# A change to a kernel

A Trainium2 kernel in raw Bass. Each change is traced through the code before it is run; then its result is given, and at the end why.

## The inputs

From the reference program:

~~~python
kernel_name = 'mk_recurrent_d2_jaxref_r4_3d0aa8'
~~~

The reference program's inputs, by name, type and shape:

~~~text
L0_attn_x: float32 [4, 2048, 256]
L0_attn_Ws: float32 [16, 256]
L0_attn_bs: float32 [16]
L0_attn_Wi: float32 [16, 256]
L0_attn_bi: float32 [16]
L0_attn_Wo: float32 [256, 16]
L0_attn_bo: float32 [256]
L0_attn_Wg: float32 [256, 256]
L0_attn_bg: float32 [256]
L0_attn_ln_w: float32 [256]
L0_attn_ln_b: float32 [256]
L0_attn_A: float32 [16, 16]
L0_ffn_Win: float32 [256, 64]
L0_ffn_bin_: float32 [64]
L0_ffn_W1: float32 [64, 16]
L0_ffn_b1: float32 [64, 16]
L0_ffn_W2: float32 [64, 16]
L0_ffn_b2: float32 [64]
L0_ffn_Wout: float32 [64, 256]
L0_ffn_bout: float32 [256]
L1_attn_Wq: float32 [256, 256]
L1_attn_bq: float32 [256]
L1_attn_Wk: float32 [256, 256]
L1_attn_bk: float32 [256]
L1_attn_Wv: float32 [256, 256]
L1_attn_bv: float32 [256]
L1_ffn_wg: float32 [256, 8]
L1_ffn_w1: float32 [8, 256, 1024]
L1_ffn_b1: float32 [8, 1024]
L1_ffn_w2: float32 [8, 1024, 256]
L1_ffn_b2: float32 [8, 256]
~~~

## The kernel

This version passes the check below. Parts that the changes do not touch are left out, as marked.

~~~python
from contextlib import ExitStack
import concourse.bass as bass
from concourse import mybir
P = 128
B, S, D = 4, 2048, 256
KD = D // P
N = B * S
NT = S // P
M, INNER = 64, 16
NR = INNER // 2
NS = 16
GRP = 32
L = 32
NCH = S // L
CPT = P // L
BANK = 512
# ... lines 17 to 41 left out
def constants():
# ... lines 43 to 49 left out
    c[NS::GRP, C_SAT] = SAT
# ... lines 51 to 55 left out
def program(nc, args):
# ... lines 57 to 62 left out
    with stack:
        def sb(name, shape, dt=F32, at=stack):
            return at.enter_context(nc.sbuf_tensor(name, shape, dt))
        v.sem = lambda name: stack.enter_context(nc.semaphore(name))
        v.cst = sb("cst", [P, C_ALL])
        v.ident = v.cst[:, C_ID:C_ID + P]
        v.ones = v.cst[:, C_ONE:C_ONE + P]
        v.iota = v.cst[:, C_IOTA:C_IOTA + P]
        v.prod_st = sb("prod_st", [P, NT, B * D])
        v.x_st = sb("x_st", [P, NT, B * D])
        v.logit_st = sb("logit_st", [P, B, NT, E])
        v.b1t = sb("b1t", [P, (E + 1) * HT])
        front = stack.enter_context(ExitStack())
        v.wqkv = sb("wqkv", [P, KD, 3 * D], at=front)
        v.bqkv = sb("bqkv", [P, 3, D], at=front)
        v.wgr = sb("wgr", [P, KD, E], at=front)
        v.wo_pad = sb("wo_pad", [P, B, D], at=front)
        v.h_st = sb("h_st", [P, L, NCH], at=front)
        early = stack.enter_context(ExitStack())
        v.wu = sb("wu", [P, KD, P], at=early)
        v.u_bias = sb("u_bias", [P, 1], at=early)
        v.wgate = sb("wgate", [P, KD, D], at=early)
        v.bgate = sb("bgate", [P, D], at=early)
        v.win2 = sb("win2", [P, KD, P], at=early)
        v.bin2 = sb("bin2", [P, 1], at=early)
# ... lines 88 to 93 stand in the diff
        v.u_st = sb("u_st", [P, L, NCH], at=early)
        prepare(nc, v)
        mix(nc, v)
        recur(nc, v)
        early.close()
        attend(nc, v)
        front.close()
        with ExitStack() as back:
            v.idx = sb("idx", [P, E * CAP // P + 2 * BLK], I32, at=back)
            v.dst = sb("dst", [P, E * CAP // P + 2 * BLK], I32, at=back)
            v.gate = sb("gate", [P, E * CAP // P + 2 * BLK], at=back)
            route(nc, v)
            experts(nc, v)
        combine(nc, v)
def prepare(nc, v):
    ident, cst = v.ident, v.cst
    with ExitStack() as c:
        def sb(name, shape, dt=F32):
            return c.enter_context(nc.sbuf_tensor(name, shape, dt))
        def psum(name, shape):
            return c.enter_context(nc.psum_tensor(name, shape, F32))
        sem = v.sem
        rs = sb("p_rs", [P, D])
        ri = sb("p_ri", [P, D])
        ra = sb("p_ra", [P, P])
        woc = sb("p_woc", [P, KD, NS + 1])
        wop = sb("p_wop", [P, KD, P])
# ... lines 121 to 129 stand in the diff
        lnwb = sb("p_lnwb", [P, 2, KD])
        lnb_b = sb("p_lnb_b", [P, KD, P])
        bsi = sb("p_bsi", [P, 2])
        b1r = sb("p_b1r", [E * HT, P])
        wu_raw = sb("p_wu_raw", [P, KD, P])
        zero = sb("p_zero", [P, 8 * D])
        ps = [psum(f"p_ps{n}", [P, BANK]) for n in range(8)]
        cleared = sem("p_cleared")
        loaded = sem("p_loaded")
        tables = sem("p_tables")
        zeroed = sem("p_zeroed")
        chain = sem("p_chain")
        turned = sem("p_turned")
        taken = sem("p_taken")
        loads = []
        def load(dst, src):
            loads.append((dst, src))
        load(cst[:, :], v.consts)
        for g in range(B):
            r = slice(GRP * g, GRP * g + NS)
            load(rs[r, :], v.Ws)
            load(ri[r, :], v.Wi)
            load(ra[r, GRP * g:GRP * g + NS], v.A)
            load(bsi[r, 0:1], v.bs.unsqueeze(1))
            load(bsi[r, 1:2], v.bi.unsqueeze(1))
        for k in range(KD):
            load(woc[:, k, 0:NS], v.Wo[k * P:(k + 1) * P, :])
            load(woc[:, k, NS:NS + 1], v.bo[k * P:(k + 1) * P].unsqueeze(1))
            load(lnwb[:, 0, k:k + 1], v.ln_w[k * P:(k + 1) * P].unsqueeze(1))
            load(lnwb[:, 1, k:k + 1], v.ln_b[k * P:(k + 1) * P].unsqueeze(1))
# ... lines 160 to 163 left out
        for j in range(2):
            r = slice(M * j, M * j + M)
            load(v.w1c[r, :], v.W1[:, NR * j:NR * j + NR])
            load(b1c[r, :], v.b1[:, NR * j:NR * j + NR])
            load(w2c[r, :], v.W2[:, NR * j:NR * j + NR])
            load(v.bin2[r, :], v.bin_.unsqueeze(1))
        load(b2f[:, :], v.b2.unsqueeze(1))
        load(v.woa[0:M, :], v.Wout)
        load(v.woa[M:M + 1, :], v.bout.unsqueeze(0))
        load(v.bgate[:, :], v.bg.partition_broadcast(P))
# ... lines 174 to 177 left out
        with nc.Block() as block:
# ... lines 179 to 184 left out
            def _(sp):
                sp.wait_ge(cleared, NCLEAR)
                for dst, src in loads:
                    sp.dma_start(dst, src).then_inc(loaded, 16)
                sp.wait_ge(loaded, 16 * len(loads))
            @block.scalar
            def _(act):
                act.wait_ge(cleared, NCLEAR)
                for b in range(B):
                    act.dma_start(v.x_st[:, :, b * D:(b + 1) * D],
# ... lines 195 to 202 left out
            def _(pe):
                pe.wait_ge(loaded, 16 * len(loads))
                for n, m in enumerate((1, 2, 3, 0)):
                    for kd in range(KD):
                        if n >= 2:
                            pe.wait_ge(taken, 2 * (n - 2) + kd + 1)
                        for ke in range(KD):
                            last = pe.transpose(ps[2 * (n % 2) + kd][:, ke * P:(ke + 1) * P],
                                                big[:, m, ke, kd * P:(kd + 1) * P], ident)
                        last.then_inc(turned, 1)
                pe.wait_ge(chain, 1)
                for k in range(KD):
                    last = pe.transpose(ps[4][:, k * P:(k + 1) * P], rs[:, k * P:(k + 1) * P], ident)
                last.then_inc(turned, 1)
                pe.transpose(ps[5][:, 0:P], ra[:, :], ident).then_inc(turned, 1)
                pe.wait_ge(chain, 2)
                for k in range(KD):
                    last = pe.transpose(ps[6][:, k * P:(k + 1) * P], wop[:, k, :], ident)
                last.then_inc(turned, 1)
                pe.transpose(ps[7][:, 0:E * HT], b1r[:, :], ident[0:E * HT, 0:E * HT]).then_inc(turned, 1)
# ... lines 223 to 228 left out
                for k in range(KD):
                    last = pe.matmul(ps[1][:, 0:D], lnb_b[:, k, :], v.wgate[:, k, :],
                                     start=(k == 0), stop=(k == KD - 1))
                last.then_inc(turned, 1)
                pe.matmul(ps[2][0:M, 0:1], sel[:, :], wbs[:, :], start=True, stop=True).then_inc(turned, 1)
            @block.vector
            def _(dve):
                dve.wait_ge(cleared, NCLEAR)
                dve.wait_ge(loaded, 16 * len(loads))
                dve.tensor_tensor(rs[:, :], rs[:, :], ri[:, :], ALU.add).then_inc(chain, 1)
# ... lines 239 to 245 left out
                for g in range(B):
                    last = dve.tensor_scalar(wop[:, :, GRP * g:GRP * g + NS + 1], woc[:, :, :], 0.5, None, ALU.mult)
                last.then_inc(chain, 1)
                linked(dve.tensor_tensor(sel[:, :], ident[:, 0:M], ident[:, M:2 * M], ALU.add))
                for r in range(NR):
                    dve.tensor_scalar(v.dsum[:, r, :], sel[:, :], w2c[:, r:r + 1], None, ALU.mult)
                linked(dve.tensor_tensor(wb[:, :], w2c[:, :], b1c[:, :], ALU.mult))
                linked(dve.tensor_reduce(wbs[:, :], wb[:, :], AX.X, ALU.add))
                dve.tensor_scalar(v.nb1c[:, :], b1c[:, :], -1.0, None, ALU.mult)
                for j in range(2):
                    dve.tensor_copy(v.win2[:, :, j * M:(j + 1) * M], win[:, :, :])
# ... lines 257 to 259 left out
                for n in range(4):
                    for kd in range(KD):
                        dve.wait_ge(turned, 2 * n + kd + 1)
                        src = ps[2 * (n % 2) + kd][:, 0:D]
                        if n == 3:
                            ins = dve.tensor_copy(v.wgate[:, kd, :], src)
                        else:
                            ins = dve.tensor_scalar(v.wqkv[:, kd, n * D:(n + 1) * D], src,
# ... lines 268 to 270 left out
                for k in range(KD):
                    dve.tensor_copy(wu_raw[:, k, :], ps[4][:, k * P:(k + 1) * P])
                    last = dve.tensor_scalar(v.wu[:, k, :], ps[4][:, k * P:(k + 1) * P], lnwb[:, 0, k:k + 1],
# ... lines 274 to 279 left out
                for g in range(B):
                    r = slice(GRP * g, GRP * g + GRP)
# ... lines 282 to 286 left out
                linked(dve.scalar_tensor_tensor(v.u_bias[:, :], ps[0][:, 0:1], bsi[:, 0:1], bsi[:, 1:2],
                                                ALU.add, ALU.add))
                linked(dve.tensor_tensor(v.u_bias[:, :], v.u_bias[:, :], cst[:, C_SAT:C_SAT + 1], ALU.add))
                dve.wait_ge(turned, 14)
                dve.tensor_tensor(v.bgate[:, :], v.bgate[:, :], ps[1][:, 0:D], ALU.add)
                for k in range(KD):
                    dve.tensor_scalar(v.wgate[:, k, :], v.wgate[:, k, :], lnwb[:, 0, k:k + 1], None, ALU.mult)
                dve.wait_ge(turned, 15)
                linked(dve.tensor_tensor(v.gconst[:, :], ps[2][0:M, 0:1], b2f[:, :], ALU.add))
def pairs(eng, body):
    with eng.Fori(0, NT // 2 - 1) as i:
        for u in range(2):
            body(i, u, True, True)
    for u in range(2):
        body(NT // 2 - 1, u, u == 0, False)
def tiles(eng, body):
    with eng.Fori(0, NT // 2 - 2) as i:
        for u in range(2):
            body(i, u, 4)
    for i in (NT // 2 - 2, NT // 2 - 1):
        for u in range(2):
            body(i, u, NT - 1 - 2 * i - u)
def mix(nc, v):
    ident = v.ident
    with ExitStack() as c:
        def sb(name, shape, dt=F32):
            return c.enter_context(nc.sbuf_tensor(name, shape, dt))
# ... lines 314 to 332 stand in the diff
        pT = psum("a_pT", [P, KD, BANK])
        pS = psum("a_pS", [P, BANK])
        pGU = psum("a_pGU", [P, BANK])
        pG = psum("a_pG", [P, B, D])
        pZ = psum("a_pZ", [P, B, D])
        passed = sem("a_passed")
        open_ = sem("a_open")
        bn = sem("a_bn")
        stats = sem("a_stats")
# ... lines 342 to 348 stand in the diff
        s2_ready = sem("a_s2_ready")
        u_done = sem("a_u_done")
        u_evac = sem("a_u_evac")
        g_done = sem("a_g_done")
        y_ready = sem("a_y_ready")
        thy_ready = sem("a_thy_ready")
        hid_ready = sem("a_hid_ready")
        hid_used = sem("a_hid_used")
        gT_ready = sem("a_gT_ready")
        z_done = sem("a_z_done")
        sf_ready = sem("a_sf_ready")
        p_done = sem("a_p_done")
        xs_ready = sem("a_xs_ready")
        q_done = sem("a_q_done")
        with nc.Block() as block:
            @block.gpsimd
            def _(pool):
                for s in (q_done,):
                    pool.sem_inc(s, 1)
# ... lines 368 to 393 stand in the diff
                    pool.wait_ge(xs_ready, t + 1)
                    pool.sem_inc(passed, 1)
                    pool.tensor_tensor(v.x_st[:, t, :], v.x_st[:, t, :], xf, ALU.add).then_inc(q_done, 1)
# ... lines 397 to 403 stand in the diff
                        last = dve.bn_stats(st[:, b, :], v.x_st[:, t, b * D:(b + 1) * D])
                    last.then_inc(bn, 1)
                    dve.wait_ge(bn, t + 1)
                    dve.sem_inc(passed, 1)
                    for b in range(B):
                        last = dve.bn_aggr(mv[:, b, :], st[:, b, :])
                    last.then_inc(stats, 1)
                def normalise(t, u, reused=True):
                    dve.wait_ge(r_ready, t + 1)
                    if reused:
                        dve.wait_ge(q_done, t - 1 + 1)
                    for b in range(B):
# ... lines 416 to 426 stand in the diff
                    t = 2 * i + u
# ... lines 428 to 448 stand in the diff
                                             sf[:, :], ALU.add, ALU.mult).then_inc(p_done, 1)
                pairs(dve, body)
            @block.scalar
# ... lines 452 to 477 stand in the diff
                    act.activation(sf[:, :], pZ[:, :, :].rearrange("p b d -> p (b d)"), ACT.Silu).then_inc(sf_ready, 1)
# ... lines 479 to 530 stand in the diff
        sem = v.sem
        ends = c.enter_context(nc.sbuf_tensor("r_ends", [P, NCH], F32))
        diff = c.enter_context(nc.sbuf_tensor("r_diff", [P, NCH], F32))
        differs = c.enter_context(nc.sbuf_tensor("r_differs", [P, 1], F32))
        flag = c.enter_context(nc.sbuf_tensor("r_flag", [1, 1], I32))
        pr = c.enter_context(nc.psum_tensor("r_p", [P, L, NCH], F32))
        pf = c.enter_context(nc.psum_tensor("r_pf", [P, BANK], F32))
        STEPS = BANK // NCH
        summed = sem("r_summed")
        state = sem("r_state")
        saved = sem("r_saved")
        compared = sem("r_compared")
        counted = sem("r_counted")
        flagged = sem("r_flagged")
        with nc.Block() as block:
            @block.tensor
            def _(pe):
                def sweep(n, first=False):
                    pe.wait_ge(state, L * n)
                    for q in range(L // STEPS):
                        ins = pe.matmul(pr[:, q * STEPS:(q + 1) * STEPS, :].rearrange("p l c -> p (l c)"), v.ident,
                                        v.u_st[:, q * STEPS:(q + 1) * STEPS, :].rearrange("p l c -> p (l c)"),
# ... lines 553 to 555 left out
                        elif q == 0:
                            pe.matmul(pr[:, 0, 1:NCH], v.at_blk[:, :], v.h_st[:, L - 1, 0:NCH - 1],
                                      start=False, stop=True, skip_group_check=True).then_inc(summed, 1)
                    for l in range(1, L):
                        pe.wait_ge(state, L * n + l)
# ... lines 561 to 567 left out
                again = pe.value_load(flag[0:1, 0:1], min_val=0, max_val=P)
                with pe.If(again > 0):
# ... lines 570 to 573 left out
            def _(act):
                def sweep(n):
                    for l in range(L):
                        act.wait_ge(summed, L * n + l + 1)
# ... lines 578 to 583 left out
                again = act.value_load(flag[0:1, 0:1], min_val=0, max_val=P)
                with act.If(again > 0):
# ... lines 586 to 589 left out
            def _(dve):
                dve.wait_ge(state, L)
                dve.tensor_copy(ends[:, :], v.h_st[:, L - 1, :]).then_inc(saved, 1)
                dve.wait_ge(saved, 1)
                dve.wait_ge(state, 2 * L)
                dve.tensor_tensor(diff[:, :], v.h_st[:, L - 1, :], ends[:, :], ALU.not_equal).then_inc(compared, 1)
# ... lines 596 to 599 left out
def attend(nc, v):
    ident = v.ident
# ... lines 602 to 604 left out
    with ExitStack() as c:
        def sb(name, shape, dt=F32):
            return c.enter_context(nc.sbuf_tensor(name, shape, dt))
        def psum(name, shape):
            return c.enter_context(nc.psum_tensor(name, shape, F32))
        sem = v.sem
        hs = [sb(f"c_hs{n}", [P, CPT, L]) for n in range(2)]
        xn = [sb(f"c_xn{n}", [P, B, D]) for n in range(2)]
        xnT = sb("c_xnT", [P, KD, BANK])
# ... lines 614 to 625 left out
        mv = sb("c_mv", [P, B, 2])
        ta = sb("c_ta", [P, B])
        r1 = sb("c_r1", [P, B])
        mhalf = sb("c_mhalf", [P, B])
# ... lines 630 to 634 left out
        pT = psum("c_pT", [P, KD, BANK])
        pX = psum("c_pX", [P, B, D])
        pY = psum("c_pY", [P, B, D])
        pL = psum("c_pL", [P, BANK])
        passed = sem("c_passed")
# ... lines 640 to 648 left out
        rchain = sem("c_rchain")
        r_ready = sem("c_r_ready")
        xn_ready = sem("c_xn_ready")
        xn_out = [sem(f"c_xn_out{n}") for n in range(2)]
        t_done = sem("c_t_done")
        t_evac = sem("c_t_evac")
# ... lines 655 to 670 left out
        def spread(ap, n):
            return ap.unsqueeze(1).broadcast_to([P, n, ap.shape[1]])
        with nc.Block() as block:
            @block.sync
            def _(sp):
                for s in xn_out:
                    sp.sem_inc(s, 16)
                rows = v.xn3_dram.rearrange("(b t p) d -> t p b d", b=B, p=P)
                with sp.Fori(0, NT // 2) as i:
                    for u in range(2):
                        t = 2 * i + u
                        sp.wait_ge(xn_ready, t + 1)
                        sp.dma_start(rows[t], xn[u][:, :, :]).then_inc(xn_out[u], 16)
# ... lines 684 to 686 left out
            def _(pool):
                pool.sem_inc(pv_step, PV + 1)
                for n, (t, value) in enumerate(((mhalf[:, :], -0.5), (eps[:, :], EPS))):
                    pool.memset(t, value).then_inc(open_, 1)
                    pool.wait_ge(open_, n + 1)
                def scale(t):
                    pool.wait_ge(stats, t + 1)
                    pool.tensor_tensor(ta[:, :], mv[:, :, 1], eps[:, :], ALU.add).then_inc(rchain, 1)
                    pool.wait_ge(rchain, t + 1)
                    pool.tensor_tensor(r1[:, :], ta[:, :], mhalf[:, :], ALU.pow).then_inc(r_ready, 1)
                for t in range(3):
                    scale(t)
                def body(i, u, left):
# ... lines 700 to 702 left out
                    for j in range(B):
                        w = B - j
                        a = att[u][:, j, j:B, :].unsqueeze(3).broadcast_to([P, w, H, DK])
                        row = vv[u][:, j, :].rearrange("p (h d) -> p h d", d=DK).unsqueeze(1).broadcast_to([P, w, H, DK])
                        o = v.prod_st[:, t, j * D:B * D]
                        part = o if j == 0 else pv[:, 0:w, :].rearrange("p i d -> p (i d)")
                        if n:
                            pool.wait_ge(pv_step, steps_through(t - 1) + n)
                            pool.sem_inc(passed, 1)
                        pool.tensor_tensor(part.rearrange("p (i h d) -> p i h d", i=w, h=H), a, row,
                                           ALU.mult).then_inc(pv_step, 1)
                        n += 1
                        if j:
                            pool.wait_ge(pv_step, steps_through(t - 1) + n)
                            pool.sem_inc(passed, 1)
                            pool.tensor_tensor(o, o, part, ALU.add).then_inc(pv_step, 1)
# ... lines 719 to 723 left out
            def _(dve):
# ... lines 725 to 728 left out
                for n in range(1, 3):
                    dve.wait_ge(bias_ready, 2 * n - 1)
                    dve.tensor_tensor(rest[:, :], flat if n == 1 else rest[:, :], part3[:, n - 1, :],
                                      ALU.subtract).then_inc(bias_ready, 1)
# ... lines 733 to 736 left out
                for n in range(3):
                    last = dve.tensor_copy(bias3[GRP * n:GRP * n + 1, :], part3[GRP * n:GRP * n + 1, n, :])
# ... lines 739 to 742 left out
                def layer0(t):
                    dve.wait_ge(o_done, t + 1)
                    dve.tensor_tensor(v.prod_st[:, t, :], pX[:, :, :].rearrange("p b d -> p (b d)"),
                                      v.prod_st[:, t, :], ALU.mult).then_inc(op_ready, 1)
                    dve.wait_ge(op_ready, t + 1)
                    dve.tensor_tensor(v.x_st[:, t, :], v.prod_st[:, t, :], v.x_st[:, t, :], ALU.add).then_inc(x1_ready, 1)
                    dve.wait_ge(x1_ready, t + 1)
                    dve.sem_inc(passed, 1)
                    for b in range(B):
                        last = dve.bn_stats(st[:, b, :], v.x_st[:, t, b * D:(b + 1) * D])
                    last.then_inc(bn, 1)
                    dve.wait_ge(bn, t + 1)
                    dve.sem_inc(passed, 1)
                    for b in range(B):
                        last = dve.bn_aggr(mv[:, b, :], st[:, b, :])
                    last.then_inc(stats, 1)
                def normalise(t, u, stores):
                    dve.wait_ge(r_ready, t + 1)
                    dve.wait_ge(xn_out[u], 16 * stores + 16)
                    for b in range(B):
                        last = dve.tensor_scalar(xn[u][:, b, :], v.x_st[:, t, b * D:(b + 1) * D],
                                                 mv[:, b, 0:1], r1[:, b:b + 1], ALU.subtract, ALU.mult)
                    last.then_inc(xn_ready, 1)
# ... lines 766 to 768 left out
                def body(i, u, left):
# ... lines 770 to 782 left out
                    for j in range(B):
                        w = B - j
                        last = dve.tensor_reduce(
                            sc[:, j, j:B, :].rearrange("p i h -> p (i h)"),
                            qk[:, PAIR0[j]:PAIR0[j] + w, :].rearrange("p i (h d) -> p (i h) d", d=DK), AX.X, ALU.add)
# ... lines 788 to 792 left out
                    dve.tensor_tensor(ex[:, :, :, :].rearrange("p j i h -> p j (i h)"),
                                      sc[:, :, :, :].rearrange("p j i h -> p j (i h)"), spread(mx[:, :], B),
                                      ALU.subtract).then_inc(ex_in, 1)
                    dve.wait_ge(ex_out, t + 1)
                    dve.tensor_reduce(den[:, :], ex[:, :, :, :].rearrange("p j i h -> p (i h) j"), AX.X,
                                      ALU.add).then_inc(sm, 1)
                    dve.wait_ge(sm, SM * t + 4)
                    dve.tensor_scalar(den[:, :], den[:, :], 1.0, None, ALU.add).then_inc(sm, 1)
# ... lines 801 to 809 left out
            def _(act):
                for s in (l_evac, v_evac):
                    act.sem_inc(s, 1)
                def states(t, u, reused=True):
                    if reused:
                        act.wait_ge(o_done, t - 1)
                        act.sem_inc(passed, 1)
                    act.activation(hs[u][:, :, :], v.h_st[:, :, bass.ts(t, CPT)].rearrange("p l c -> p c l"),
                                   ACT.Copy).then_inc(hs_ready, 1)
                def take(dst, src, done, evac, t):
                    act.wait_ge(done, t + 1)
                    act.activation(dst[:, :, :], src[:, :, :], ACT.Copy).then_inc(evac, 1)
                def take_qk(t, u, reused=True):
                    if reused:
# ... lines 824 to 826 left out
                def take_v(t, u, reused=True):
                    if reused:
# ... lines 829 to 831 left out
                    act.sem_inc(passed, 1)
                    act.activation(v.logit_st[:, :, t, :], pL[:, 0:B * E].rearrange("p (b e) -> p b e", e=E),
                                   ACT.Copy).then_inc(l_evac, 1)
                states(0, 0, reused=False)
                states(1, 1, reused=False)
                take(xnT, pT, t_done, t_evac, 0)
                states(2, 0)
                take_qk(0, 0, reused=False)
                take_v(0, 0, reused=False)
                take(xnT, pT, t_done, t_evac, 1)
                take_qk(1, 1)
                def body(i, u, left):
# ... lines 844 to 850 left out
                    if left >= 2:
                        take(xnT, pT, t_done, t_evac, t + 2)
# ... lines 853 to 855 left out
            def _(pe):
# ... lines 857 to 864 left out
                def turn(t, u):
                    pe.wait_ge(xn_ready, t + 1)
                    for kk in range(KD):
                        for b in range(B):
                            last = pe.transpose(pT[:, kk, b * P:(b + 1) * P], xn[u][:, b, kk * P:(kk + 1) * P], ident)
                    last.then_inc(t_done, 1)
# ... lines 871 to 875 left out
                def body(i, u, left):
                    t = 2 * i + u
                    pe.wait_ge(t_evac, t + 1)
# ... lines 879 to 906 left out
def route(nc, v):
    W = NG * E
    K2 = TOPK * NG
    with ExitStack() as c:
        def sb(name, shape, dt=F32):
            return c.enter_context(nc.sbuf_tensor(name, shape, dt))
        sem = v.sem
# ... lines 914 to 919 left out
        before = sb("d_before", [P, E, K2])
# ... lines 921 to 955 left out
        with nc.Block() as block:
            @block.vector
            def _(dve):
# ... lines 959 to 966 left out
                for k in range(TOPK):
                    src = lg if k == 0 else lg2[:, :, :]
# ... lines 969 to 978 left out
                dve.tensor_tensor(dl[:, :], best[:, 1, :], best[:, 0, :], ALU.subtract).then_inc(e_in, 1)
# ... lines 980 to 1032 left out
            def _(pe):
                for s in one_used:
                    pe.sem_inc(s, 1)
# ... lines 1036 to 1049 left out
def experts(nc, v):
    with ExitStack() as c:
        def sb(name, shape, dt=F32):
            return c.enter_context(nc.sbuf_tensor(name, shape, dt))
        def psum(name, shape):
            return c.enter_context(nc.psum_tensor(name, shape, F32))
        sem = v.sem
# ... lines 1057 to 1083 left out
        pT = psum("e_pT", [P, KD, BANK])
# ... lines 1085 to 1087 left out
        passed = sem("e_passed")
# ... lines 1089 to 1104 left out
        t_done = sem("e_t_done")
# ... lines 1106 to 1123 left out
        with nc.Block() as block:
# ... lines 1125 to 1153 left out
            def _(pool):
                pool.dma_start(b2b[0], v.eb2[0].partition_broadcast(P)).then_inc(y_out[1], 16)
                def gather(n, u):
                    pool.wait_ge(icols, n + 1)
                    pool.sem_inc(passed, 1)
# ... lines 1159 to 1164 left out
                with pool.Fori(0, NGR // 2) as i:
                    for u in range(2):
                        gather(2 * i + u + 2, u)
                        pool.wait_ge(yo_ready, 2 * i + u + 1)
                        pool.sem_inc(passed, 1)
# ... lines 1170 to 1177 left out
            def _(dve):
                dve.sem_inc(h_lo_ready, 1)
                dve.sem_inc(yb_ready, 1)
                dve.sem_inc(b2_in[0], 16)
                def take_icol(n, u):
                    dve.tensor_copy(icol[u][:, :], v.idx[:, bass.ts(n, BLK)]).then_inc(icols, 1)
                def take_gcol(n, u):
                    dve.tensor_copy(dcol[u][:, :], v.dst[:, bass.ts(n, BLK)])
                    dve.tensor_copy(gcol[u][:, :], v.gate[:, bass.ts(n, BLK)]).then_inc(gcols, 1)
                def largest(e, eu):
                    dve.wait_ge(w1_in, 16 * (e + 1))
                    dve.wait_ge(w2_in, 16 * (e + 1))
                    dve.sem_inc(passed, 1)
                    dve.tensor_copy(b1c[eu][:, :], v.b1t[:, bass.ts(e, HT)]).then_inc(step, 1)
# ... lines 1192 to 1195 left out
                def largest_of_all(e):
                    dve.wait_ge(most_turned, e + 1)
                    dve.tensor_reduce(most3[:, :], pT[0:3, 0, 0:P], AX.X, ALU.max).then_inc(step, 1)
# ... lines 1199 to 1201 left out
                def scales(e, eu):
                    dve.wait_ge(most_spread, e + 1)
                    dve.sem_inc(passed, 1)
                    dve.tensor_copy(bound[:, :], pT[:, 1, 0:3]).then_inc(step, 1)
                    dve.wait_ge(step, STEPS * e + 3)
                    dve.scalar_tensor_tensor(bound[:, 2:3], bound[:, 0:1], float(D), bound[:, 2:3],
                                             ALU.mult, ALU.add).then_inc(step, 1)
                    dve.wait_ge(step, STEPS * e + 4)
                    dve.tensor_scalar(bound[:, :], bound[:, :], LEAST, None, ALU.max).then_inc(step, 1)
                    dve.wait_ge(step, STEPS * e + 5)
                    dve.tensor_scalar(power[:, :], bound[:, :].bitcast(I32), EXPONENT, None,
                                      ALU.bitwise_and).then_inc(step, 1)
                    dve.wait_ge(step, STEPS * e + 6)
                    dve.tensor_scalar(scale[eu][:, :], power[:, :], -1.0, float((127 + 127 + RANGE_LOG2) << 23),
                                      ALU.mult, ALU.add).then_inc(step, 1)
                    dve.wait_ge(step, STEPS * e + 7)
                    two = power[:, :].bitcast(F32)
                    s = scale[eu][:, :].bitcast(F32)
                    dve.tensor_scalar(h_scale[eu][:, :], two[:, 0:1], s[:, 2:3], 1.0 / (RANGE * X_SCALE),
                                      ALU.mult, ALU.mult)
                    dve.tensor_scalar(y_scale[eu][:, :], two[:, 1:2], two[:, 2:3], 1.0 / (RANGE * RANGE),
                                      ALU.mult, ALU.mult)
                    dve.tensor_scalar(b1c[eu][:, :], b1c[eu][:, :], s[:, 2:3], None, ALU.mult).then_inc(step, 1)
                    dve.wait_ge(step, STEPS * e + STEPS)
                    dve.sem_inc(scales_ready, 1)
                def lower_w1(e, eu):
                    dve.wait_ge(w1_hi_ready, e + 1)
                    dve.scalar_tensor_tensor(w1_lo[:, :, :].rearrange("p k h -> p (k h)"), raw[:, 0, :],
                                             scale[eu][:, 0:1].bitcast(F32),
                                             w1_hi[:, :, :].rearrange("p k h -> p (k h)"),
                                             ALU.mult, ALU.subtract).then_inc(w1_lo_ready, 1)
                def lower_w2(e, eu, h):
                    dve.wait_ge(w2_hi_ready, HT * e + h + 1)
                    dve.scalar_tensor_tensor(w2_lo[:, h, :], raw[:, 1, h * D:(h + 1) * D],
                                             scale[eu][:, 1:2].bitcast(F32), w2_hi[:, h, :],
                                             ALU.mult, ALU.subtract).then_inc(w2_lo_ready, 1)
                def x_lower(n):
                    dve.wait_ge(x_hi_ready, n + 1)
                    dve.sem_inc(passed, 1)
                    dve.scalar_tensor_tensor(x_lo[:, :, :], pT[:, :, :], X_SCALE, x_hi[:, :, :],
                                             ALU.mult, ALU.subtract).then_inc(x_lo_ready, 1)
# ... lines 1243 to 1250 left out
                def body(e, eu, g, n):
                    u = g % 2
                    for h in range(HT):
                        dve.wait_ge(h_ready, HT * n + h + 1 + 1)
                        if h % 2:
                            dve.sem_inc(passed, 1)
                            dve.tensor_copy(h_hi[:, h, :], h_all[1][:, :]).then_inc(odd_ready, 1)
                            dve.wait_ge(odd_ready, HT // 2 * n + h // 2 + 1)
                        dve.tensor_tensor(h_lo[:, h, :], h_all[h % 2][:, :], h_hi[:, h, :],
                                          ALU.subtract).then_inc(h_lo_ready, 1)
# ... lines 1261 to 1280 left out
                    dve.scalar_tensor_tensor(yo[u][:, :, :], pY[:, :, :], y_scale[eu][:, 0:1],
                                             b2b[eu].unsqueeze(1).broadcast_to([P, BLK, D]),
                                             ALU.mult, ALU.add).then_inc(yb_ready, 1)
# ... lines 1284 to 1290 left out
            def _(act):
                act.sem_inc(h_ready, 1)
                def upper_w1(e, eu):
                    act.wait_ge(scales_ready, e + 1)
                    act.sem_inc(passed, 1)
# ... lines 1296 to 1300 left out
                def x_upper(n):
                    act.wait_ge(t_done, n + 1)
                    act.activation(x_hi[:, :, :], pT[:, :, :], ACT.Copy, scale=X_SCALE).then_inc(x_hi_ready, 1)
# ... lines 1304 to 1321 left out
            def _(pe):
                def turn(u, uses):
                    pe.wait_ge(x_in[u], 16 * BLK * uses)
                    for k in range(KD):
                        for q in range(BLK):
                            last = pe.transpose(pT[:, k, q * P:(q + 1) * P], xg[u][:, q, k * P:(k + 1) * P], v.ident)
                    last.then_inc(t_done, 1)
                def turn_most(e):
                    pe.wait_ge(most_ready, e + 1)
                    pe.transpose(pT[0:3, 0, 0:P], most[:, :], v.ident).then_inc(most_turned, 1)
                def spread_most(e):
                    pe.wait_ge(diag_ready, e + 1)
                    pe.matmul(pT[:, 1, 0:3], v.ones[0:3, :], diag[:, :], start=True, stop=True).then_inc(most_spread, 1)
# ... lines 1335 to 1338 left out
                def body(e, eu, g, n):
                    u = g % 2
                    if g == 0:
                        pe.wait_ge(w1_lo_ready, e + 1)
                        pe.sem_inc(passed, 1)
# ... lines 1344 to 1361 left out
                    for q in range(BLK):
                        cols = slice(q * P, (q + 1) * P)
                        for h in range(HT):
                            if q == 0:
                                if g == 0:
                                    pe.wait_ge(w2_lo_ready, HT * e + h + 1)
                                    pe.sem_inc(passed, 1)
# ... lines 1369 to 1378 left out
def combine(nc, v):
    with ExitStack() as c:
        def sb(name, shape, dt=F32):
            return c.enter_context(nc.sbuf_tensor(name, shape, dt))
        sem = v.sem
# ... lines 1384 to 1392 left out
        with nc.Block() as block:
            @block.sync
            def _(sp):
                for s in o_out:
                    sp.sem_inc(s, 16)
                rows = v.y_dram.rearrange("(k b t p) d -> t k p b d", k=TOPK, b=B, p=P)
                dst = v.out.rearrange("b (t p) d -> t p b d", p=P)
# ... lines 1400 to 1404 left out
                def body(i, u, more, two_more):
                    t = 2 * i + u
                    sp.wait_ge(o_ready, t + 1)
                    sp.dma_start(dst[t], o[u][:, :].rearrange("p (b d) -> p b d", b=B)).then_inc(o_out[u], 16)
# ... lines 1409 to 1414 left out
            def _(dve):
                def add(t, u, uses):
                    dve.wait_ge(y_in[u], 32 * uses)
                    dve.tensor_tensor(ya[u][:, :], ya[u][:, :], yb[u][:, :], ALU.add).then_inc(sum_ready, 1)
                add(0, 0, 1)
                def body(i, u, more, two_more):
# ... lines 1421 to 1425 left out
                    dve.tensor_tensor(o[u][:, :], ya[u][:, :], v.prod_st[:, t, :], ALU.mult).then_inc(sg_ready, 1)
                    dve.wait_ge(sg_ready, t + 1)
                    dve.tensor_tensor(o[u][:, :], o[u][:, :], v.x_st[:, t, :], ALU.add).then_inc(o_ready, 1)
# ... lines 1429 to 1454 left out
~~~

## The check

Each version is built for the chip and then run in the instruction-level simulator with its race detector on. The run must end, and the outputs must be finite and agree with the reference within bounds. A version can fail by a data race, a semaphore race, a deadlock, NaN or inf, wrong values, a read of memory that it has not written, or a refusal by the build. The simulator fills memory that was never written with NaN and refuses most reads of bytes that still belong to an earlier tile. The race detector takes semaphore waits and drains, with what follows from them, as order. Queue order serves between TensorE's matmuls and transposes, except in the row-tile case below; on another engine it does not order a compute instruction's write after an earlier compute instruction's read, whatever the distance. It also counts as data races, when nothing orders them, two engines on one PSUM bank and 32-partition quadrant, reads included; two matmuls from different row tiles of one tiling mode into one bank and quadrant; and two Pool instructions in which different Q7 cores both read or both write the same 16 partitions, the cores being counted from each operand's start partition. A wait on an engine's compute instruction covers its earlier compute instructions. Most reads of SBUF or PSUM bytes last written under another tensor's name are refused, padding included.

## Change 1, to the kernel above

~~~diff
--- before.py
+++ after.py
@@ -88,6 +88,8 @@
         v.w1c = sb("w1c", [P, NR], at=early)
         v.nb1c = sb("nb1c", [P, NR], at=early)
         v.dsum = sb("dsum", [P, NR, M], at=early)
+        v.w2c = sb("w2c", [P, NR], at=early)
+        v.sel = sb("sel", [P, M], at=early)
         v.gconst = sb("gconst", [M, 1], at=early)
         v.woa = sb("woa", [M + 1, D], at=early)
         v.at_blk = sb("at_blk", [P, P], at=early)
@@ -121,9 +123,9 @@
         wot = sb("p_wot", [P, D])
         big = sb("p_big", [P, 4, KD, D])
         win = sb("p_win", [P, KD, M])
-        w2c = sb("p_w2c", [P, NR])
+        w2c = v.w2c
         b1c = sb("p_b1c", [P, NR])
-        sel = sb("p_sel", [P, M])
+        sel = v.sel
         wb = sb("p_wb", [P, NR])
         wbs = sb("p_wbs", [P, 1])
         b2f = sb("p_b2f", [M, 1])
@@ -314,19 +316,22 @@
         def psum(name, shape):
             return c.enter_context(nc.psum_tensor(name, shape, F32))
         sem = v.sem
-        NHID = 4
+        NPE = NR // 2
+        HR = NPE + 1
+        MERGE = 8
         xn = [sb(f"a_xn{n}", [P, B, D]) for n in range(2)]
-        x2 = sb("a_x2", [P, B, D])
         xnT = sb("a_xnT", [P, KD, BANK])
-        x2T = sb("a_x2T", [P, KD, BANK])
-        hid = [sb(f"a_hid{n}", [P, BANK]) for n in range(NHID)]
+        hid = [sb(f"a_hid{n}", [P, BANK]) for n in range(NPE)]
+        one = [sb(f"a_one{n}", [P, BANK]) for n in range(2)]
+        acc = sb("a_acc", [P, BANK])
+        us = sb("a_us", [P, P])
         s2 = sb("a_s2", [P, BANK])
         gT = sb("a_gT", [M + 1, BANK])
         sf = sb("a_sf", [P, B * D])
         st = sb("a_st", [P, B, 6])
         mv = sb("a_mv", [P, B, 2])
         r1 = sb("a_r1", [P, B])
-        r12 = sb("a_r12", [P, B])
+        again = [sb(f"a_again{n}", [P, B]) for n in range(2)]
         ta = sb("a_ta", [P, B])
         mhalf = sb("a_mhalf", [P, B])
         eps = sb("a_eps", [P, B])
@@ -342,7 +347,10 @@
         rchain = sem("a_rchain")
         r_ready = sem("a_r_ready")
         xn_ready = sem("a_xn_ready")
-        x2_ready = sem("a_x2_ready")
+        again_ready = sem("a_again_ready")
+        us_ready = sem("a_us_ready")
+        ut_done = sem("a_ut_done")
+        merge = sem("a_merge")
         t_done = sem("a_t_done")
         t_evac = sem("a_t_evac")
         s_done = sem("a_s_done")
@@ -368,26 +376,24 @@
                 for n, (t, value) in enumerate(((gT[M:M + 1, :], 1.0), (mhalf[:, :], -0.5), (eps[:, :], EPS))):
                     pool.memset(t, value).then_inc(open_, 1)
                     pool.wait_ge(open_, n + 1)
-                def scales(t):
+                def scales(t, u):
                     pool.wait_ge(stats, t + 1)
                     pool.tensor_tensor(ta[:, :], mv[:, :, 1], eps[:, :], ALU.add).then_inc(rchain, 1)
-                    pool.wait_ge(rchain, 6 * t + 1)
-                    pool.tensor_tensor(r1[:, :], ta[:, :], mhalf[:, :], ALU.pow).then_inc(rchain, 1)
-                    pool.wait_ge(rchain, 6 * t + 2)
+                    pool.wait_ge(rchain, 4 * t + 1)
+                    pool.tensor_tensor(r1[:, :], ta[:, :], mhalf[:, :], ALU.pow).then_inc(r_ready, 1)
+                    pool.wait_ge(r_ready, t + 1)
                     pool.tensor_tensor(ta[:, :], mv[:, :, 1], r1[:, :], ALU.mult).then_inc(rchain, 1)
-                    pool.wait_ge(rchain, 6 * t + 3)
+                    pool.wait_ge(rchain, 4 * t + 2)
                     pool.tensor_tensor(ta[:, :], ta[:, :], r1[:, :], ALU.mult).then_inc(rchain, 1)
-                    pool.wait_ge(rchain, 6 * t + 4)
+                    pool.wait_ge(rchain, 4 * t + 3)
                     pool.tensor_tensor(ta[:, :], ta[:, :], eps[:, :], ALU.add).then_inc(rchain, 1)
-                    pool.wait_ge(rchain, 6 * t + 5)
-                    pool.tensor_tensor(ta[:, :], ta[:, :], mhalf[:, :], ALU.pow).then_inc(rchain, 1)
-                    pool.wait_ge(rchain, 6 * t + 6)
-                    pool.tensor_tensor(r12[:, :], ta[:, :], r1[:, :], ALU.mult).then_inc(r_ready, 1)
-                scales(0)
+                    pool.wait_ge(rchain, 4 * t + 4)
+                    pool.tensor_tensor(again[u][:, :], ta[:, :], mhalf[:, :], ALU.pow).then_inc(again_ready, 1)
+                scales(0, 0)
                 def body(i, u, more, two_more):
                     t = 2 * i + u
                     if more:
-                        scales(t + 1)
+                        scales(t + 1, 1 - u)
                     pool.wait_ge(sf_ready, t + 1 + 1)
                     xf = xn[u][:, :, :].rearrange("p b d -> p (b d)")
                     pool.tensor_tensor(xf, xf, sf[:, :], ALU.mult).then_inc(xs_ready, 1)
@@ -397,7 +403,7 @@
                 pairs(pool, body)
             @block.vector
             def _(dve):
-                for s in (hid_ready, p_done, y_ready):
+                for s in (hid_ready, p_done, y_ready, u_evac):
                     dve.sem_inc(s, 1)
                 def measure(t):
                     for b in range(B):
@@ -416,11 +422,6 @@
                         last = dve.tensor_scalar(xn[u][:, b, :], v.x_st[:, t, b * D:(b + 1) * D],
                                                  mv[:, b, 0:1], r1[:, b:b + 1], ALU.subtract, ALU.mult)
                     last.then_inc(xn_ready, 1)
-                    dve.wait_ge(t_done, 2 * t)
-                    for b in range(B):
-                        last = dve.tensor_scalar(x2[:, b, :], v.x_st[:, t, b * D:(b + 1) * D],
-                                                 mv[:, b, 0:1], r12[:, b:b + 1], ALU.subtract, ALU.mult)
-                    last.then_inc(x2_ready, 1)
                 measure(0)
                 normalise(0, 0, reused=False)
                 def body(i, u, more, two_more):
@@ -428,21 +429,49 @@
                     if more:
                         measure(t + 1)
                     dve.wait_ge(s2_ready, t + 1 + 1)
-                    for r in range(NR):
-                        if r == NHID:
+                    def unit(dst, r):
+                        return dve.tensor_scalar(dst[:, :], s2[:, :], v.w1c[:, r:r + 1], v.nb1c[:, r:r + 1],
+                                                 ALU.mult, ALU.max)
+                    def add(src, r):
+                        return dve.scalar_tensor_tensor(acc[:, :], src[:, :], v.w2c[:, r:r + 1], acc[:, :],
+                                                        ALU.mult, ALU.add)
+                    for r in range(NPE):
+                        dve.wait_ge(hid_used, HR * t + r + 1)
+                        unit(hid[r], r).then_inc(hid_ready, 1)
+                        if r == 1:
+                            dve.wait_ge(again_ready, t + 1)
                             dve.wait_ge(u_done, t + 1)
-                            dve.sem_inc(passed, 1)
-                            dve.tensor_copy(v.u_st[:, :, bass.ts(t, CPT)].rearrange("p l c -> p c l"),
-                                            pGU[:, 0:P].rearrange("p (c l) -> p c l", l=L)).then_inc(u_evac, 1)
-                        dve.wait_ge(hid_used, 8 * t + max(0, r - NHID + 1) + 1)
-                        dve.tensor_scalar(hid[r % NHID][:, :], s2[:, :], v.w1c[:, r:r + 1], v.nb1c[:, r:r + 1],
-                                          ALU.mult, ALU.max).then_inc(hid_ready, 1)
+                            dve.tensor_tensor(us[:, :].rearrange("p (b n) -> p b n", b=B),
+                                              pGU[:, 0:P].rearrange("p (b n) -> p b n", b=B),
+                                              again[u][:, :].unsqueeze(2).broadcast_to([P, B, GRP]),
+                                              ALU.mult).then_inc(us_ready, 1)
+                    unit(one[0], NPE).then_inc(merge, 1)
+                    unit(one[1], NPE + 1).then_inc(merge, 1)
+                    dve.wait_ge(merge, MERGE * t + 1)
+                    dve.wait_ge(hid_used, HR * t + HR)
+                    dve.tensor_scalar(acc[:, :], one[0][:, :], v.w2c[:, NPE:NPE + 1], None, ALU.mult).then_inc(merge, 1)
+                    unit(one[0], NPE + 2).then_inc(merge, 1)
+                    dve.wait_ge(merge, MERGE * t + 3)
+                    add(one[1], NPE + 1).then_inc(merge, 1)
+                    unit(one[1], NPE + 3).then_inc(merge, 1)
+                    dve.wait_ge(merge, MERGE * t + 5)
+                    add(one[0], NPE + 2).then_inc(merge, 1)
+                    dve.wait_ge(ut_done, t + 1)
+                    dve.sem_inc(passed, 1)
+                    dve.tensor_copy(v.u_st[:, :, bass.ts(t, CPT)].rearrange("p l c -> p c l"),
+                                    pS[:, 0:P].rearrange("p (c l) -> p c l", l=L)).then_inc(u_evac, 1)
+                    dve.wait_ge(merge, MERGE * t + 7)
+                    add(one[1], NPE + 3).then_inc(merge, 1)
+                    dve.wait_ge(merge, MERGE * t + MERGE)
+                    dve.sem_inc(hid_ready, 1)
                     if more:
                         normalise(t + 1, 1 - u)
                     dve.wait_ge(g_done, t + 1)
                     dve.sem_inc(passed, 1)
-                    dve.tensor_tensor(v.prod_st[:, t, :].rearrange("p (b d) -> p b d", b=B), pG[:, :, :], v.bgate[:, :].unsqueeze(1).broadcast_to([P, B, D]),
-                                      ALU.add).then_inc(y_ready, 1)
+                    for b in range(B):
+                        last = dve.scalar_tensor_tensor(v.prod_st[:, t, b * D:(b + 1) * D], pG[:, b, :],
+                                                        again[u][:, b:b + 1], v.bgate[:, :], ALU.mult, ALU.add)
+                    last.then_inc(y_ready, 1)
                     dve.wait_ge(thy_ready, t + 1)
                     dve.wait_ge(sf_ready, t + 1 + 1)
                     dve.scalar_tensor_tensor(v.prod_st[:, t, :], v.prod_st[:, t, :], 1.0,
@@ -452,26 +481,23 @@
             def _(act):
                 for s in (s2_ready, gT_ready, sf_ready):
                     act.sem_inc(s, 1)
-                def evac(t, part):
-                    act.wait_ge(t_done, 2 * t + part + 1)
-                    act.activation((xnT, x2T)[part][:, :, :], pT[:, :, :], ACT.Copy).then_inc(t_evac, 1)
-                evac(0, 0)
-                evac(0, 1)
+                def evac(t):
+                    act.wait_ge(t_done, t + 1)
+                    act.activation(xnT[:, :, :], pT[:, :, :], ACT.Copy).then_inc(t_evac, 1)
+                evac(0)
                 def body(i, u, more, two_more):
                     t = 2 * i + u
                     act.wait_ge(s_done, t + 1)
-                    act.wait_ge(hid_ready, 8 * t + 1)
+                    act.wait_ge(hid_ready, HR * t + 1)
                     act.activation(s2[:, :], pS[:, :], ACT.Identity, bias=v.bin2[:, 0:1]).then_inc(s2_ready, 1)
-                    act.wait_ge(hid_used, 8 * t + 8 + 1)
+                    act.wait_ge(hid_used, HR * t + HR + HR)
                     act.wait_ge(z_done, t + 1)
                     act.activation(gT[0:M, :], pGU[0:M, :], ACT.Identity, bias=v.gconst[:, 0:1]).then_inc(gT_ready, 1)
                     if more:
-                        evac(t + 1, 0)
+                        evac(t + 1)
                     act.wait_ge(y_ready, t + 1 + 1)
                     act.sem_inc(passed, 1)
                     act.activation(v.prod_st[:, t, :], v.prod_st[:, t, :], ACT.Tanh, scale=0.5).then_inc(thy_ready, 1)
-                    if more:
-                        evac(t + 1, 1)
                     act.wait_ge(z_done, t + 1 + 1)
                     act.wait_ge(q_done, t + 1)
                     act.wait_ge(p_done, t + 1)
@@ -479,52 +505,51 @@
                 pairs(act, body)
             @block.tensor
             def _(pe):
-                for s in (hid_used, z_done):
-                    pe.sem_inc(s, 1)
+                pe.sem_inc(z_done, 1)
+                pe.sem_inc(hid_used, HR)
                 pe.wait_ge(open_, 3)
-                def turn(t, part, src, ready):
-                    pe.wait_ge(ready, t + 1)
-                    pe.wait_ge(t_evac, 2 * t + part)
+                def turn(t, u):
+                    pe.wait_ge(xn_ready, t + 1)
                     for k in range(KD):
                         for b in range(B):
-                            last = pe.transpose(pT[:, k, b * P:(b + 1) * P], src[:, b, k * P:(k + 1) * P], ident)
+                            last = pe.transpose(pT[:, k, b * P:(b + 1) * P], xn[u][:, b, k * P:(k + 1) * P], ident)
                     last.then_inc(t_done, 1)
-                turn(0, 0, xn[0], xn_ready)
-                turn(0, 1, x2, x2_ready)
+                turn(0, 0)
                 def body(i, u, more, two_more):
                     t = 2 * i + u
-                    pe.wait_ge(t_evac, 2 * t + 1)
-                    pe.wait_ge(s2_ready, t + 1)
+                    pe.wait_ge(t_evac, t + 1)
+                    pe.wait_ge(u_evac, t + 1)
                     for k in range(KD):
                         last = pe.matmul(pS[:, :], v.win2[:, k, :], xnT[:, k, :], start=(k == 0), stop=(k == KD - 1))
                     last.then_inc(s_done, 1)
-                    pe.wait_ge(t_evac, 2 * t + 2)
                     pe.wait_ge(gT_ready, t + 1)
                     for b in range(B):
                         for k in range(KD):
-                            last = pe.matmul(pGU[GRP * b:GRP * b + GRP, 0:P], v.wu[:, k, GRP * b:GRP * b + GRP],
-                                             x2T[:, k, b * P:(b + 1) * P], start=(k == 0), stop=(k == KD - 1))
+                            last = pe.matmul(pGU[:, GRP * b:GRP * b + GRP], xnT[:, k, b * P:(b + 1) * P],
+                                             v.wu[:, k, GRP * b:GRP * b + GRP], start=(k == 0), stop=(k == KD - 1))
                     last.then_inc(u_done, 1)
                     pe.wait_ge(y_ready, t + 1)
                     for b in range(B):
                         for k in range(KD):
-                            last = pe.matmul(pG[:, b, :], x2T[:, k, b * P:(b + 1) * P], v.wgate[:, k, :],
+                            last = pe.matmul(pG[:, b, :], xnT[:, k, b * P:(b + 1) * P], v.wgate[:, k, :],
                                              start=(k == 0), stop=(k == KD - 1))
                     last.then_inc(g_done, 1)
-                    pe.wait_ge(u_evac, t + 1)
-                    for r in range(NR):
-                        pe.wait_ge(hid_ready, 8 * t + r + 1 + 1)
-                        pe.matmul(pGU[0:M, :], v.dsum[:, r, :], hid[r % NHID][:, :], start=(r == 0),
-                                  stop=(r == NR - 1)).then_inc(hid_used, 1)
+                    pe.wait_ge(us_ready, t + 1)
+                    for r in range(NPE):
+                        pe.wait_ge(hid_ready, HR * t + r + 1 + 1)
+                        pe.matmul(pGU[0:M, :], v.dsum[:, r, :], hid[r][:, :], start=(r == 0),
+                                  stop=False).then_inc(hid_used, 1)
+                    pe.wait_ge(s2_ready, t + 1 + 1)
+                    pe.transpose(pS[:, 0:P], us[:, :], ident).then_inc(ut_done, 1)
+                    pe.wait_ge(hid_ready, HR * t + HR + 1)
+                    pe.matmul(pGU[0:M, :], v.sel[:, :], acc[:, :], start=False, stop=True).then_inc(hid_used, 1)
                     if more:
-                        turn(t + 1, 0, xn[1 - u], xn_ready)
+                        turn(t + 1, 1 - u)
                     pe.wait_ge(gT_ready, t + 1 + 1)
                     pe.wait_ge(sf_ready, t + 1)
                     for b in range(B):
                         last = pe.matmul(pZ[:, b, :], gT[:, b * P:(b + 1) * P], v.woa[:, :], start=True, stop=True)
                     last.then_inc(z_done, 1)
-                    if more:
-                        turn(t + 1, 1, x2, x2_ready)
                 pairs(pe, body)
 def recur(nc, v):
     with ExitStack() as c:
~~~

### Trace

1. The diff, hunk by hunk.
   - `w2c` and `sel` move from `prepare` to `early`, with aliases left in `prepare`.
   - `mix` drops `x2`, `x2T` and `r12`. It adds four `hid`, two `one`, `acc`, `us` and `again[2]`.
   - New semaphores are `again_ready`, `us_ready`, `ut_done` and `merge`; `x2_ready` goes.
   - Pool `scales`: `r_ready` now fires on the second instruction, `rchain` steps by 4, and the last pow writes `again[u]`.
   - DVE: `u_evac` is seeded and the second normalise goes. Four units go to PE and four merge into `acc`. `us` is scaled from `pGU`, `u_st` is copied from `pS`, and y is scaled by `again`.
   - ACT: one `evac` per tile, with `HR` counts.
   - PE: one `turn`, swapped U operands, a transpose of `us` into `pS`, and an `acc` matmul.

2. Counts. `NPE = 4`, `HR = 5`, `MERGE = 8`. `hid_ready` starts at 1 and gains 4 units plus one `dve.sem_inc(hid_ready, 1)`, so 5 per tile. `hid_used` starts at 5 and gains 4 plus 1. At t=0, r=0 the DVE waits for 1 and passes. At t=1, r=0 it waits for 6, the first matmul of tile 0. The `acc` wait at t=1 is 10, tile 0's `acc` matmul. ACT at t=0 waits for 5+5=10, all of tile 0; at t=15 it waits for 85 = 5+80. The counts agree.

3. Does the sequencer increment of `hid_ready` outrun a unit? It follows `wait_ge(merge, MERGE * t + MERGE)`. The merges are unit, unit, acc, unit, add, unit, add, add: 8. A wait on the eighth covers the earlier DVE instructions, so both units and every read of `s2` are finished. Closed.

4. Can it deadlock at t=0? PE passes `t_evac` 1, `u_evac` 1 (seed), `gT_ready` 1 and `y_ready` 1 (seeds), then waits for `us_ready` 1. DVE gives it after `again_ready` 1 and `u_done` 1, neither of which depends on PE's later work. PE then takes four hids, transposes, and raises `ut_done`. DVE finishes the merge and normalises tile 1. PE's `turn(1, 1)` follows, and ACT's `evac(1)` precedes its y wait, which DVE can meet from `g_done`. At t=15 `more` is false on all four engines. No cycle is seen.

5. PSUM. U writes `pGU` columns 0:128, after `gT_ready` has freed the bank. DVE reads it, and the hid matmuls wait for `us_ready`. The transpose into `pS` waits for `s2_ready` t+2, so ACT has read the bank; the next S matmuls wait for `u_evac` t+1. The U groups run one after another, so each `start` clearing bits harms no unfinished group; data is kept, as the Trainium skill's PSUM page says. The first hid matmul starts a fresh group on the two quadrants that the final `acc` matmul also uses. No conflict.

6. Values and shapes. U gives [token, unit] per batch, `us` multiplies by `again[:, b]`, and the transpose gives [unit, token]. Since `xn` already holds r1, the product equals the old r12 scaling. The gate is scaled before `bgate` is added. The second merge half uses `max(s2*w1c, nb1c)` times `w2c` through `sel`, matching `dsum`. `w2c` and `sel` are written in `prepare` under the same tensors that `mix` reads. Finite and equal.

7. Pool `scales`. The removed form put `r_ready` on the last instruction, so DVE's wait covered all Pool reads of `mv` and `ta`. Now it is `tensor_tensor(r1, ta, mhalf, ALU.pow).then_inc(r_ready, 1)`, and afterwards Pool runs `tensor_tensor(ta, mv[:, :, 1], r1, ALU.mult)`, a read of `mv`. Does anything hold DVE's next `bn_aggr(mv...)` behind that read? At t=0 DVE does `measure(0)`, `normalise(0)` (wait `r_ready` 1), then body 0: `measure(1)` runs `bn_stats`, waits `bn` 2, and writes `mv`. `again_ready` 1 is waited for only later, at r==1. `r_ready` 1 covers Pool's first two instructions, not the third. The write and the read are unordered.

8. Middle trip. `scales(t)` runs in Pool body t−1, and DVE writes `mv` for t+1 at the head of body t. Its waits in between are `g_done`, `thy_ready`, and `sf_ready` t+1. ACT's Silu waits for `q_done` t, which with the seed is Pool's residual of body t−2, before `scales(t)`. PE's waits on DVE and ACT bring only `r_ready` t+1 with them. So the overlap stays open in steady state too.

9. `ta` on Pool. The last pow of `scales(0, 0)` reads `ta`; `scales(1, 1)` then writes it after `wait_ge(stats, 2)`. That stats comes from `measure(1)`, which knows only `r_ready` 1. Nothing covers the pow, and Pool queue order does not serve for a write after a read. For later tiles `wait_ge(xs_ready, t + 1)` lies between and covers it.

10. DVE merge. `tensor_scalar(acc, one[0], ...)` reads `one[0]`, and the next instruction, `unit(one[0], NPE + 2)`, writes it. The last wait is `MERGE * t + 1` (and `hid_used`), before the read. The same holds for `add(one[1], NPE + 1)` followed by `unit(one[1], NPE + 3)`: the wait of +3 precedes the read. DVE queue order does not order a write after an earlier read for the detector, so both pairs are unordered in every tile.

11. `again[u]`: Pool rewrites it for t+2 after `stats` t+3, raised in DVE body t+1, past the y reads of body t and their `p_done` wait. Closed.

12. Weighing. Counts, banks and arithmetic hold, and no deadlock appears. Three kinds of unordered access remain: `mv` between DVE and Pool, `ta` within Pool, and `one[0]`/`one[1]` within DVE. The first and last recur in nearly every tile on the printed lines alone, so the expected first failure is a reported data race, early in `mix`.

Verdict before the run: it fails with a data race (chance of passing: 3 in 100).

### Result

The version failed with a data race.

~~~text
RaceCondition: Single-core race (core 0)
WRITE(a_mv) without proper synchronization with prior op READ(a_mv) which is Pool instruction #17, but this WRITE is only synchronized with Pool instructions through #16.
Prior Instruction I-294 :  PL TensorTensor wait:S[a_r_ready]>=1 out=[dt.float32@a_ta_set:[[4, 128], [1, 4]]] in=[dt.float32@a_mv_set+1:[[8, 128], [2, 4]], dt.float32@a_r1_set:[[4, 128], [1, 4]]] op=AluOpType.mult  update:S[a_rchain]++1
Current Instruction I-466 : DVE BNStatsAggregate out=[dt.float32@a_mv_set:[[8, 128], [1, 2]]] in=[dt.float32@a_st_set:[[24, 128], [1, 6]]] 
~~~

## Trying a fix

Step 7 found it: Pool #17 is the mult reading `a_mv` after `r_ready`, which covers only through #16; I-466 is `measure(1)`'s `bn_aggr`. `again_ready` covers #17 and step 9's pow. Step 10's `one` pairs need their `merge` waits before the overwriting units.

~~~diff
--- before.py
+++ after.py
@@ -410,4 +410,5 @@
                         last = dve.bn_stats(st[:, b, :], v.x_st[:, t, b * D:(b + 1) * D])
                     last.then_inc(bn, 1)
+                    dve.wait_ge(again_ready, t)
                     dve.wait_ge(bn, t + 1)
                     dve.sem_inc(passed, 1)
@@ -451,9 +452,9 @@
                     dve.wait_ge(hid_used, HR * t + HR)
                     dve.tensor_scalar(acc[:, :], one[0][:, :], v.w2c[:, NPE:NPE + 1], None, ALU.mult).then_inc(merge, 1)
+                    dve.wait_ge(merge, MERGE * t + 3)
                     unit(one[0], NPE + 2).then_inc(merge, 1)
-                    dve.wait_ge(merge, MERGE * t + 3)
                     add(one[1], NPE + 1).then_inc(merge, 1)
+                    dve.wait_ge(merge, MERGE * t + 5)
                     unit(one[1], NPE + 3).then_inc(merge, 1)
-                    dve.wait_ge(merge, MERGE * t + 5)
                     add(one[0], NPE + 2).then_inc(merge, 1)
                     dve.wait_ge(ut_done, t + 1)
~~~

`measure(t)` now waits for all of `scales(t - 1)` before `bn_aggr`, and its `stats` carries that order back to Pool's next write of `ta`. At t=0 the count is 0. `scales(t - 1)` needs only the earlier measurement, so no cycle arises. Each `one` buffer is rewritten after its read, with eight `merge` counts kept. No space is added. The remaining risk is another race that the early report hid. Chance of passing: 82 in 100.

The patched version passed the check.

The run confirms that the patched version passes the check; it was not run on a chip. The patch cures the fault. It gives up the overlap of `bn_aggr` with the tail of `scales`. No run tested the `merge` hunk alone. The forecast's "needs only the earlier measurement" is false: from t=3 `scales(t - 1)` also follows Pool's `sf_ready` wait of body t−3, which DVE has itself passed, so no cycle arises.

## Why change 1 failed

A wait on a compute instruction's increment covers that instruction and its engine's compute instructions before it, not those after. The check's rule on waits gives this. Before the change the increment sat on the last Pool instruction of `scales`, so one wait covered every read in it. The Trainium skill's architecture page agrees: engines run in parallel, and unsynchronised access to the same memory is a real hazard. A chip is exposed too. In the reported case four `tensor_scalar` and four `bn_stats` stand between the `r_ready` wait and the overwrite, so Pool would have to be late for a wrong variance to be read; not run.

The trace in hindsight. Step 7 decided it and named the reported pair, including coverage of Pool's first two `scales` instructions only.

Step 11 is false in "their `p_done` wait": DVE only increments `p_done`, and ACT waits on it. The door is still closed, because `stats` t+3 covers the earlier DVE reads of `again[u]`. Step 1's "adds four `hid`" is false: `NHID` was already 4, so the number of `hid` buffers does not change. In step 5 the S matmuls that follow tile t's transpose, those of body t+1, wait for `u_evac` t+2, not t+1; with the seed that is tile t's copy, so the order holds. Step 8's list of DVE's waits is incomplete: `normalise(t)` also waits for `q_done` t after `r_ready`, and `measure(t + 1)` waits for `bn` t+2. The first reaches only Pool's residual of body t−2 and the second only DVE's own work, so the overlap that step 8 found stays open.

The result settles the `mv` doubt. Step 9's fault, on `ta`, is absent from the patched version: `stats` 2 now follows `again_ready` 1. Step 10's `one` pairs are real in the failing code by the check's rule on a write after a read. The patched version orders them, but the failing run stopped before it could report either.

To carry over. When an increment is moved to an earlier instruction of a chain, list the later instructions of that chain and check what now orders their reads and writes against the next conflicting access to the same buffer, on another engine or on the same one.
